# A change to a kernel

A Trainium2 kernel in Tile for eight cores. Each change is traced through the code before it is run; then its result is given, and at the end why.

## The inputs

From the reference program:

~~~python
kernel_name = 'mk_xattn_ffn_d1_seqx_r8_21a750'
~~~

The reference program's inputs, by name, type and shape, before any split over the cores:

~~~text
x: bfloat16 [16, 128, 256]
ctx_2048: bfloat16 [16, 128, 256]
L0_xattn_Wq: bfloat16 [256, 256]
L0_xattn_Wk: bfloat16 [64, 256]
L0_xattn_Wv: bfloat16 [64, 256]
L0_xattn_Wfc: bfloat16 [256, 256]
L0_xattn_bfc: bfloat16 [256]
L0_ffn_w_router: bfloat16 [256, 16]
L0_ffn_we1: bfloat16 [16, 256, 128]
L0_ffn_we3: bfloat16 [16, 256, 128]
L0_ffn_we2: bfloat16 [16, 128, 256]
L0_ffn_ws1: bfloat16 [256, 512]
L0_ffn_ws3: bfloat16 [256, 512]
L0_ffn_ws2: bfloat16 [512, 256]
~~~

## The kernel

This version passes the check below.

~~~python
from contextlib import ExitStack
from concourse import bass, libnrt, mybir
BF = mybir.dt.bfloat16
F32 = mybir.dt.float32
ACT = mybir.ActivationFunctionType
ALU = mybir.AluOpType
AX = mybir.AxisListType
ENG = mybir.EngineType
CORES = ("core_a", "core_b", "hbm")
D = 256
E = 16
SHIFT = 32.0
def input_shard_spec():
    return {
        "x": (CORES, None, None),
        "ctx_2048": (CORES, None, None),
    }
def kernel(tc, ins, outs):
    nc = tc.nc
    out = outs[0]
    with (
        tc.sbuf_pool(name="const", bufs=1) as cp,
        tc.sbuf_pool(name="work", bufs=2) as wp,
        tc.psum_pool(name="sm", bufs=2) as psm,
        tc.psum_pool(name="avp", bufs=1) as pav,
        tc.psum_pool(name="flp", bufs=1) as pfl,
        ExitStack() as late,
    ):
        early = ExitStack()
        pbig = early.enter_context(tc.psum_pool(name="big", bufs=2))
        ph = []
        def ctile(shape, dt, name):
            return cp.tile(shape, dt, name=name)
        xt = ctile([128, 2, D], BF, "xt")
        ct = ctile([128, 2, D], BF, "ct")
        wq = ctile([128, 2, D], BF, "wq")
        wk = ctile([64, D], BF, "wk")
        wv = ctile([64, D], BF, "wv")
        wfc = ctile([128, 2, D], BF, "wfc")
        bfc = ctile([128, D], BF, "bfc")
        wr = ctile([128, 2, E], BF, "wr")
        we1 = ctile([128, E, 2, 128], BF, "we1")
        we3 = ctile([128, E, 2, 128], BF, "we3")
        we2 = ctile([128, E, D], BF, "we2")
        ws1 = ctile([128, 2, 512], BF, "ws1")
        ws3 = ctile([128, 2, 512], BF, "ws3")
        ws2 = ctile([128, 4, D], BF, "ws2")
        nc.sync.dma_start(out=xt[:, 0], in_=ins["x"][0])
        nc.scalar.dma_start(out=ct[:], in_=ins["ctx_2048"][:].rearrange("b p d -> p b d"))
        nc.sync.dma_start(out=wk[:], in_=ins["L0_xattn_Wk"][:])
        nc.sync.dma_start(out=wq[:], in_=ins["L0_xattn_Wq"][:].rearrange("(t p) d -> p t d", p=128))
        nc.sync.dma_start(out=xt[:, 1], in_=ins["x"][1])
        nc.sync.dma_start(out=wv[:], in_=ins["L0_xattn_Wv"][:])
        ident = ctile([128, 128], BF, "ident")
        mk4 = ctile([128, 4, 4], F32, "mk4")
        mask = ctile([128, 4], F32, "mask")
        shift = ctile([128, 1], F32, "shift")
        nhalf = ctile([128, 1], F32, "nhalf")
        dummy = ctile([1, 1], F32, "dummy")
        vaug = ctile([128, 2, 8, 9], BF, "vaug")
        def dma_weights():
            nc.sync.dma_start(out=wfc[:], in_=ins["L0_xattn_Wfc"][:].rearrange("(t p) d -> p t d", p=128))
            nc.sync.dma_start(out=bfc[:], in_=ins["L0_xattn_bfc"][:].unsqueeze(0).broadcast_to([128, D]))
            nc.sync.dma_start(out=wr[:], in_=ins["L0_ffn_w_router"][:].rearrange("(p t) e -> p t e", t=2))
            nc.sync.dma_start(out=ws1[:], in_=ins["L0_ffn_ws1"][:].rearrange("(p t) h -> p t h", t=2))
            nc.sync.dma_start(out=ws3[:], in_=ins["L0_ffn_ws3"][:].rearrange("(p t) h -> p t h", t=2))
            nc.sync.dma_start(out=ws2[:], in_=ins["L0_ffn_ws2"][:].rearrange("(t p) d -> p t d", p=128))
            for q in range(4):
                es = slice(4 * q, 4 * q + 4)
                nc.sync.dma_start(out=we1[:, es], in_=ins["L0_ffn_we1"][es].rearrange("e (p t) h -> p e t h", t=2))
                nc.sync.dma_start(out=we3[:, es], in_=ins["L0_ffn_we3"][es].rearrange("e (p t) h -> p e t h", t=2))
                nc.sync.dma_start(out=we2[:, es], in_=ins["L0_ffn_we2"][es].rearrange("e p d -> p e d"))
        dma_weights()
        def w(shape, dt, tag, bufs=2):
            return wp.tile(shape, dt, name=tag, tag=tag, bufs=bufs)
        def sm(shape, dt, name):
            return psm.tile(shape, dt, name=name, tag="sm")
        def avt(shape, dt, name):
            return pav.tile(shape, dt, name=name, tag="av")
        zt = ctile([128, 512], BF, "zt")
        scr = []
        def fill(n, cols=128):
            if not scr:
                scr.append(pfl.tile([128, 512], F32, name="fill", tag="fill"))
            for _ in range(n):
                nc.tensor.matmul(scr[0][:, 0:cols], lhsT=zt[:, 0:128], rhs=zt[:, 0:cols], start=True, stop=True)
        def bn(src):
            st = w([128, 6], F32, "st")
            nc.vector.bn_stats(st[:], src)
            return st
        def aggr(st):
            mv = w([128, 2], F32, "mv")
            nc.vector.bn_aggr(mv[:], st[:])
            return mv
        def rstd(mv):
            rs = w([128, 1], F32, "rs")
            nc.vector.tensor_scalar_add(rs[:], mv[:, 1:2], 1e-5)
            nc.gpsimd.tensor_tensor(out=rs[:], in0=rs[:], in1=nhalf[:], op=ALU.pow)
            return rs
        def sub_mean(src, mv):
            xc = w([128, D], BF, "xc")
            nc.vector.tensor_scalar(out=xc[:], in0=src, scalar1=mv[:, 0:1], scalar2=None, op0=ALU.subtract)
            return xc
        def center(src, st):
            mv = aggr(st)
            rs = rstd(mv)
            return sub_mean(src, mv), rs
        def diag(rs):
            dg = w([128, 128], BF, "dg")
            nc.vector.tensor_scalar(out=dg[:], in0=ident[:], scalar1=rs[:], scalar2=None, op0=ALU.mult)
            return dg
        def flat(t):
            return t[:].rearrange("p a b -> p (a b)")
        ctT = ctile([128, 2, 2, 128], BF, "ctT")
        wkT = ctile([128, 2, 8, 4, 8], BF, "wkT")
        wvT = ctile([128, 2, 64], BF, "wvT")
        wqT = ctile([128, 2, 2, 128], BF, "wqT")
        wfcT = ctile([128, 2, 2, 128], BF, "wfcT")
        kTm = ctile([128, 2, 2, 4, 128], BF, "kTm")
        qT = ctile([128, 2, 2, 128], BF, "qT")
        mask_b = mask[:].unsqueeze(2).broadcast_to([128, 4, 128])
        def ctx_T(b):
            ps = sm([128, 2, 128], BF, "ctps") if b == 0 else avt([128, 2, 128], BF, "ctps")
            for kt in range(2):
                nc.tensor.transpose(ps[:, kt], ct[:, b, kt * 128:(kt + 1) * 128], ident[:])
            nc.scalar.copy(ctT[:, b], ps[:])
        def wk_T():
            ps = sm([128, 2, 64], BF, "wkps")
            for kt in range(2):
                nc.tensor.transpose(ps[:, kt], wk[:, kt * 128:(kt + 1) * 128], ident[0:64, 0:64])
            for kt in range(2):
                nc.vector.tensor_copy(wkT[:, kt], ps[:, kt].rearrange("p (g d) -> p g d", d=8)
                                      .unsqueeze(2).broadcast_to([128, 8, 4, 8]))
        def wv_T():
            ps = sm([128, 2, 64], BF, "wvps")
            for kt in range(2):
                nc.tensor.transpose(ps[:, kt], wv[:, kt * 128:(kt + 1) * 128], ident[0:64, 0:64])
            nc.vector.tensor_copy(wvT[:], ps[:])
        wqps = {}
        def wq_T(ft):
            ps = pbig.tile([128, 2, 128], BF, name="wqps", tag="big")
            for kt in range(2):
                nc.tensor.transpose(ps[:, kt], wq[:, ft, kt * 128:(kt + 1) * 128], ident[:])
            wqps[ft] = ps
        def wq_copy(ft):
            nc.scalar.copy(wqT[:, ft], wqps[ft][:])
        def wfc_T():
            scr.clear()
            ps = pfl.tile([128, 4, 128], BF, name="wfps", tag="fill")
            for i in range(4):
                nc.tensor.transpose(ps[:, i], wfc[:, i % 2, (i // 2) * 128:(i // 2 + 1) * 128], ident[:])
            nc.vector.tensor_copy(wfcT[:].rearrange("p a b c -> p (a b c)"), flat(ps))
        def v_proj(b):
            ps = sm([128, 64], F32, "vps")
            for kt in range(2):
                nc.tensor.matmul(ps[:], lhsT=ctT[:, b, kt], rhs=wvT[:, kt], start=kt == 0, stop=kt == 1)
            nc.vector.tensor_copy(vaug[:, b, :, 0:8], ps[:].rearrange("p (g d) -> p g d", d=8))
        def k_mm(ps, b, gs):
            for kt in range(2):
                nc.tensor.matmul(ps, lhsT=wkT[:, kt, gs * 4:(gs + 1) * 4].rearrange("p g r d -> p (g r d)"),
                                 rhs=ctT[:, b, kt], start=kt == 0, stop=kt == 1)
        kps0 = {}
        def k_proj0(gs):
            kps0[gs] = (avt if gs == 0 else sm)([128, 128], F32, "kps")
            k_mm(kps0[gs][:], 0, gs)
        def k_mask_dve(gs):
            nc.vector.tensor_tensor(out=kTm[:, 0, gs], in0=kps0[gs][:].unsqueeze(1).broadcast_to([128, 4, 128]),
                                    in1=mask_b, op=ALU.mult)
        def k_mask_act(gs, hh):
            nc.scalar.activation(out=kTm[:, 0, gs, hh], in_=kps0[gs][:], func=ACT.Copy, scale=mask[:, hh:hh + 1])
        def k_proj1():
            ps = avt([128, 2, 128], F32, "kps1")
            for gs in range(2):
                k_mm(ps[:, gs], 1, gs)
            kt1 = w([128, 2, 128], BF, "kt1", bufs=1)
            nc.vector.tensor_copy(kt1[:], ps[:])
            for gs in range(2):
                nc.gpsimd.tensor_tensor(out=kTm[:, 1, gs], in0=kt1[:, gs].unsqueeze(1).broadcast_to([128, 4, 128]),
                                        in1=mask_b, op=ALU.mult)
        xnTs = {}
        def xn_T(b, xc, dg):
            ps = sm([128, 2, 128], F32, "xnps")
            for kt in range(2):
                nc.tensor.matmul(ps[:, kt], lhsT=xc[:, kt * 128:(kt + 1) * 128], rhs=dg[:], start=True, stop=True)
            xnT = w([128, 2, 128], BF, "xnT")
            nc.vector.tensor_copy(xnT[:], ps[:])
            xnTs[b] = xnT
        def q_mm(ps, b, gs):
            for kt in range(2):
                nc.tensor.matmul(ps, lhsT=wqT[:, gs, kt], rhs=xnTs[b][:, kt], start=kt == 0, stop=kt == 1)
        def q_proj0(gs):
            ps = sm([128, 128], F32, "qps")
            q_mm(ps[:], 0, gs)
            nc.vector.tensor_copy(qT[:, 0, gs], ps[:])
        def q_proj1():
            ps = sm([128, 2, 128], F32, "qps1")
            for gs in range(2):
                q_mm(ps[:, gs], 1, gs)
            nc.vector.tensor_copy(qT[:, 1], ps[:])
        exs = {}
        avs = {}
        def scores(b, c):
            gs, gp = divmod(c, 2)
            sc = pbig.tile([128, 2, 4, 128], F32, name="sc", tag="big")
            for hh in range(4):
                for j in range(2):
                    r = 32 * (gp * 2 + j)
                    nc.tensor.matmul(sc[:, j, hh], lhsT=kTm[r:r + 32, b, gs, hh], rhs=qT[r:r + 32, b, gs],
                                     start=True, stop=True)
            ex = w([128, 8, 128], BF, "ex", bufs=8)
            nc.scalar.activation(out=flat(ex), in_=sc[:].rearrange("p a b c -> p (a b c)"), func=ACT.Exp,
                                 scale=8 ** -0.5, bias=shift[:])
            exs[b, c] = ex
        def av(b, c):
            if c == 0:
                avs[b] = [avt([128, 16, 9], F32, "av")]
            if c == 2:
                avs[b].append(sm([128, 16, 9], F32, "avB"))
            t, h0 = avs[b][c // 2], 8 * (c % 2)
            for j in range(2):
                for hh in range(4):
                    nc.tensor.matmul(t[:, h0 + j * 4 + hh], lhsT=exs[b, c][:, j * 4 + hh],
                                     rhs=vaug[:, b, c * 2 + j], start=True, stop=True)
        oTs = {}
        def attn_rec(b, part):
            nc.vector.reciprocal(recs[:, b, 16 * part:16 * part + 16], avs[b][part][:, :, 8])
        def attn_out(b, part):
            o = w([128, 16, 8], BF, f"o{part}")
            rec = recs[:, b, 16 * part:16 * part + 16]
            nc.vector.tensor_tensor(out=o[:], in0=avs[b][part][:, :, 0:8],
                                    in1=rec.unsqueeze(2).broadcast_to([128, 16, 8]), op=ALU.mult)
            os_[b, part] = o
        os_ = {}
        recs = ctile([128, 2, 32], F32, "recs")
        clamped = ctile([128, 2, 32], F32, "clamped")
        fine = ctile([128, 1], F32, "fine")
        onec = ctile([128, 1], F32, "onec")
        flag = ctile([1, 1], mybir.dt.int32, "flag")
        def guard_a():
            nc.gpsimd.tensor_scalar(out=clamped[:], in0=recs[:], scalar1=1e-25, scalar2=1e30, op0=ALU.max, op1=ALU.min)
        def guard_b():
            nc.vector.scalar_tensor_tensor(out=clamped[:], in0=clamped[:], scalar=1.0, in1=recs[:], op0=ALU.mult,
                                           op1=ALU.is_equal, accum_out=fine[:])
        def guard_c():
            ps = pfl.tile([1, 1], F32, name="flps", tag="fill")
            nc.tensor.matmul(ps[:], lhsT=fine[:], rhs=onec[:], start=True, stop=True)
            nc.vector.tensor_scalar(out=flag[:], in0=ps[:], scalar1=8192.0, scalar2=None, op0=ALU.not_equal)
        ops_ = {}
        def attn_T(b, gs):
            ops_[b] = sm([128, 128], BF, "ops")
            nc.tensor.transpose(ops_[b][:], os_[b, gs][:].rearrange("p a b -> p (a b)"), ident[:])
        def oT_copy(b, gs):
            oTs[b, gs] = w([128, 128], BF, f"oT{gs}")
            nc.vector.tensor_copy(oTs[b, gs][:], ops_[b][:])
        xTs, cws, fpss = {}, {}, {}
        xs = [ctile([128, D], F32, f"x1{b}") for b in range(2)]
        def fc_pre(b):
            fps = sm([128, D], F32, "fps")
            nc.tensor.matmul(fps[:], lhsT=ident[:], rhs=xt[:, b], start=True, stop=False)
            nc.tensor.matmul(fps[:], lhsT=ident[:], rhs=bfc[:], start=False, stop=False)
            fpss[b] = fps
        def fc(b, kt):
            nc.tensor.matmul(fpss[b][:], lhsT=oTs[b, kt][:], rhs=wfcT[:, kt].rearrange("p a b -> p (a b)"),
                             start=False, stop=kt == 1)
        def x1_copy(b):
            (nc.vector.tensor_copy if b == 0 else nc.scalar.copy)(xs[b][:], fpss[b][:])
        x2ps_ = {}
        def x2_T(b, xc, dg):
            ps = sm([128, 2, 128], F32, "x2ps")
            for kt in range(2):
                nc.tensor.matmul(ps[:, kt], lhsT=xc[:].rearrange("p (k t) -> p k t", t=2)[:, :, kt], rhs=dg[:],
                                 start=True, stop=True)
            x2ps_[b] = ps
        def xT_copy(b):
            xT = w([128, 2, 128], BF, "xT")
            nc.vector.tensor_copy(xT[:], x2ps_[b][:])
            xTs[b] = xT
        rt = {}
        lpss = {}
        def router_mm(b):
            lps = pfl.tile([128, E], F32, name="lps", tag="fill")
            for kt in range(2):
                nc.tensor.matmul(lps[:], lhsT=xTs[b][:, kt], rhs=wr[:, kt], start=kt == 0, stop=kt == 1)
            lpss[b] = lps
        def r_max(b):
            m8 = w([128, 8], F32, "m8")
            nc.vector.max(m8[:], lpss[b][:])
            rt[b, "m8"] = m8
        def r_th(b):
            nhm = w([128, 1], F32, "nhm")
            nc.vector.tensor_scalar_mul(nhm[:], rt[b, "m8"][:, 0:1], -0.5)
            th = w([128, E], F32, "th")
            nc.scalar.activation(out=th[:], in_=lpss[b][:], func=ACT.Tanh, scale=0.5, bias=nhm[:])
            nc.vector.memset(rt[b, "m8"][:, 4:8], 3e38)
            rt[b, "th"] = th
        def r_mr(b):
            mr = w([128, E], F32, "mr")
            nc.vector.match_replace(mr[:], rt[b, "m8"][:], lpss[b][:], -3e38)
            rt[b, "mr"] = mr
        def r_den(b):
            den = w([128, E], F32, "den")
            nc.vector.tensor_scalar(out=den[:], in0=rt[b, "th"][:], scalar1=-1.0, scalar2=1.0, op0=ALU.mult, op1=ALU.add)
            rt[b, "den"] = den
        def r_rcp(b):
            den = rt[b, "den"]
            nc.vector.reciprocal(den[:], den[:])
        def r_ew(b):
            ew = w([128, E], F32, "ew")
            nc.vector.scalar_tensor_tensor(out=ew[:], in0=rt[b, "th"][:], scalar=1.0, in1=rt[b, "den"][:], op0=ALU.add,
                                           op1=ALU.mult)
            rt[b, "ew"] = ew
        def r_es(b):
            es = w([128, E], F32, "es")
            ssum = w([128, 1], F32, "ssum")
            nc.vector.scalar_tensor_tensor(out=es[:], in0=rt[b, "mr"][:], scalar=-3e38, in1=rt[b, "ew"][:],
                                           op0=ALU.is_equal, op1=ALU.mult, accum_out=ssum[:])
            rt[b, "es"] = es, ssum
        def r_sr(b):
            ssum = rt[b, "es"][1]
            nc.vector.reciprocal(ssum[:], ssum[:])
        def r_cw(b):
            es, ssum = rt[b, "es"]
            cw = w([128, E], BF, "cw")
            nc.vector.tensor_scalar(out=cw[:], in0=es[:], scalar1=ssum[:], scalar2=0.8, op0=ALU.mult, op1=ALU.mult)
            cws[b] = cw
        def cw_bcast(b):
            ps = pfl.tile([E, 128], BF, name="cwps", tag="fill")
            nc.tensor.transpose(ps[:], cws[b][:], ident[:])
            cwps_[b] = ps
        cwps_ = {}
        def cw_send(b):
            ps = cwps_[b]
            cwT = w([E, 128], BF, "cwT")
            nc.scalar.copy(cwT[:], ps[:])
            dr = tc.dram_tile([E, 128], BF, name=f"cwd{b}")
            nc.sync.dma_start(out=dr[:], in_=cwT[:])
            cb = w([128, E, 128], BF, "cb")
            nc.sync.dma_start(out=cb[:], in_=dr[:].unsqueeze(0).broadcast_to([128, E, 128]))
            cbs[b] = cb
        gts, yps_, cbs = {}, {}, {}
        ys = [ctile([128, D], BF, f"y{b}") for b in range(2)]
        order = [(b, q) for b in range(2) for q in range(-1, 4)]
        sls = {}
        hps = {}
        def Hmm(i, v):
            b, q = order[i]
            hp = ph[0].tile([128, 4, 128], F32, name="hp", tag="hp")
            for u in range(4):
                for kt in range(2):
                    lw = (ws1, ws3)[v][:, kt, u * 128:(u + 1) * 128] if q < 0 else (we1, we3)[v][:, 4 * q + u, kt]
                    nc.tensor.matmul(hp[:, u], lhsT=lw, rhs=xTs[b][:, kt], start=kt == 0, stop=kt == 1)
            hps[i, v] = hp
        def Ha(i, v):
            b, q = order[i]
            t = w([128, 512], BF, ("sl", "h3")[v], bufs=4)
            nc.scalar.activation(out=t[:], in_=flat(hps[i, v]), func=(ACT.Silu, ACT.Copy)[v],
                                 scale=0.2 if v and q < 0 else 1.0)
            sls[i, v] = t
        def H(i):
            for v in range(2):
                Hmm(i, v)
                Ha(i, v)
        def G(i):
            sl, h3 = sls[i, 0], sls[i, 1]
            g1 = w([128, 4, 128], BF, "g1", bufs=10)
            nc.vector.tensor_tensor(out=flat(g1), in0=h3[:], in1=sl[:], op=ALU.mult)
            gts[i] = g1
        def M(i):
            b, q = order[i]
            g = w([128, 4, 128], BF, "g", bufs=8)
            nc.vector.tensor_tensor(out=g[:], in0=gts[i][:], in1=cbs[b][:, 4 * q:4 * q + 4], op=ALU.mult)
            gts[i] = g
        def O(i):
            b, q = order[i]
            first, last = q < 0, q == 3
            if first and b not in yps_:
                yps_[b] = (avt, sm)[b]([128, D], F32, "yps")
            for u in range(4):
                rw = ws2[:, u] if q < 0 else we2[:, 4 * q + u]
                nc.tensor.matmul(yps_[b][:], lhsT=gts[i][:, u], rhs=rw, start=first and u == 0,
                                 stop=last and u == 3)
        def Y(b):
            nc.vector.tensor_tensor(out=ys[b][:], in0=yps_[b][:], in1=xs[b][:], op=ALU.add)
        def attn_max(b):
            t = pfl.tile([128, 32, 9], F32, name="avm", tag="fill")
            avs[b] = [t[:, 0:16], t[:, 16:32]]
            for g in range(8):
                gs, r = g // 4, 32 * (g % 4)
                sc = sm([128, 4, 128], F32, "scm")
                nc.tensor.matmul(flat(sc), lhsT=qT[r:r + 32, b, gs], rhs=kTm[r:r + 32, b, gs].rearrange("p h k -> p (h k)"),
                                 start=True, stop=True)
                mx = w([128, 4], F32, "mx")
                nc.vector.tensor_reduce(out=mx[:], in_=sc[:], axis=AX.X, op=ALU.max)
                df = w([128, 4, 128], F32, "df")
                nc.vector.tensor_tensor(out=df[:], in0=sc[:], in1=mx[:].unsqueeze(2).broadcast_to([128, 4, 128]),
                                        op=ALU.subtract)
                exm = w([128, 4, 128], BF, "exm")
                nc.scalar.activation(out=flat(exm), in_=flat(df), func=ACT.Exp, scale=8 ** -0.5)
                pt = ph[0].tile([128, 4, 128], BF, name="pt", tag="hp")
                for hh in range(4):
                    nc.tensor.transpose(pt[:, hh], exm[:, hh], ident[:])
                exT = w([128, 4, 128], BF, "exT")
                nc.vector.tensor_copy(exT[:], pt[:])
                for hh in range(4):
                    nc.tensor.matmul(t[:, g * 4 + hh], lhsT=exT[:, hh], rhs=vaug[:, b, g], start=True, stop=True)
        def redo(b):
            attn_max(b)
            for gs in range(2):
                attn_rec(b, gs)
                attn_out(b, gs)
                attn_T(b, gs)
                oT_copy(b, gs)
            fc_pre(b)
            fc(b, 0)
            fc(b, 1)
            mv = w([128, 2], F32, "mv")
            nc.vector.bn_aggr(mv[:], bn(fpss[b][:])[:])
            rs = w([128, 1], F32, "rs")
            nc.vector.tensor_scalar_add(rs[:], mv[:, 1:2], 1e-5)
            nc.scalar.activation(out=rs[:], in_=rs[:], func=ACT.Sqrt)
            nc.vector.reciprocal(rs[:], rs[:])
            xc = w([128, D], BF, "xc")
            nc.vector.tensor_scalar(out=xc[:], in0=fpss[b][:], scalar1=mv[:, 0:1], scalar2=None, op0=ALU.subtract)
            x1_copy(b)
            x2_T(b, xc, diag(rs))
            xT_copy(b)
            router_mm(b)
            for f in (r_max, r_th, r_mr, r_den, r_rcp, r_ew, r_es, r_sr, r_cw):
                f(b)
            cb = w([128, E, 128], BF, "cb")
            for j in range(4):
                ps = sm([128, 4, 128], F32, "cbps")
                for u in range(4):
                    e = 4 * j + u
                    nc.tensor.matmul(ps[:, u], lhsT=cws[b][:, e:e + 1].broadcast_to([128, 128]), rhs=ident[:],
                                     start=True, stop=True)
                nc.scalar.copy(cb[:, 4 * j:4 * j + 4], ps[:])
            cbs[b] = cb
            for i in range(5 * b, 5 * b + 5):
                H(i)
                G(i)
                if order[i][1] >= 0:
                    M(i)
                O(i)
            Y(b)
        with tc.manual_schedule(engines={ENG.PE, ENG.Activation, ENG.DVE, ENG.Pool}):
            nc.gpsimd.memset(ident[:], 0.0)
            nc.gpsimd.affine_select(out=ident[:], in_=ident[:], compare_op=ALU.not_equal, fill=1.0,
                                    base=0, pattern=[[-1, 128]], channel_multiplier=1)
            nc.gpsimd.memset(mk4[:], 1.0)
            nc.gpsimd.affine_select(out=mk4[:], in_=mk4[:], compare_op=ALU.is_ge, fill=0.0,
                                    base=0, pattern=[[-32, 4], [-8, 4]], channel_multiplier=1)
            nc.gpsimd.affine_select(out=mk4[:], in_=mk4[:], compare_op=ALU.is_ge, fill=0.0,
                                    base=7, pattern=[[32, 4], [8, 4]], channel_multiplier=-1)
            nc.vector.memset(dummy[:], 0.0)
            nc.vector.memset(zt[:], 0.0)
            fill(5, 512)
            fill(1)
            nc.scalar.activation(out=dummy[:], in_=dummy[:], func=ACT.Exp)
            nc.vector.memset(nhalf[:], -0.5)
            nc.vector.memset(shift[:], -SHIFT)
            nc.gpsimd.memset(onec[:], 1.0)
            nc.vector.memset(vaug[:], 1.0)
            nc.vector.tensor_reduce(out=mask[:], in_=mk4[:].rearrange("p g h -> p h g"), axis=AX.X, op=ALU.add)
            xc0, rs0 = center(xt[:, 0], bn(xt[:, 0]))
            ctx_T(0)
            wk_T()
            fill(4)
            dg0 = diag(rs0)
            k_proj0(0)
            fill(1)
            st1 = bn(xt[:, 1])
            xn_T(0, xc0, dg0)
            wq_T(0)
            wq_T(1)
            k_proj0(1)
            fill(2)
            k_mask_act(0, 0)
            k_mask_act(0, 1)
            wq_copy(0)
            k_mask_act(0, 2)
            k_mask_act(0, 3)
            q_proj0(0)
            wq_copy(1)
            k_mask_dve(1)
            fill(2)
            ctx_T(1)
            scores(0, 0)
            q_proj0(1)
            xc1, rs1 = center(xt[:, 1], st1)
            scores(0, 1)
            wv_T()
            k_proj1()
            fill(8)
            v_proj(0)
            dg1 = diag(rs1)
            scores(0, 2)
            fill(3)
            xn_T(1, xc1, dg1)
            v_proj(1)
            wfc_T()
            scores(0, 3)
            q_proj1()
            av(0, 0)
            av(0, 1)
            attn_rec(0, 0)
            attn_out(0, 0)
            av(0, 2)
            scores(1, 0)
            av(0, 3)
            attn_rec(0, 1)
            attn_T(0, 0)
            oT_copy(0, 0)
            attn_out(0, 1)
            scores(1, 1)
            fill(2)
            fc_pre(0)
            attn_T(0, 1)
            oT_copy(0, 1)
            scores(1, 2)
            fc(0, 0)
            fc(0, 1)
            st = bn(fpss[0][:])
            mv = aggr(st)
            rs = rstd(mv)
            xc = sub_mean(fpss[0][:], mv)
            x1_copy(0)
            fill(4)
            av(1, 0)
            scores(1, 3)
            av(1, 1)
            nc.scalar.activation(out=dummy[:], in_=dummy[:], func=ACT.Silu)
            fill(9)
            dg = diag(rs)
            x2_T(0, xc, dg)
            xT_copy(0)
            attn_rec(1, 0)
            av(1, 2)
            fill(2)
            router_mm(0)
            r_max(0)
            attn_out(1, 0)
            r_th(0)
            early.close()
            ph.append(late.enter_context(tc.psum_pool(name="hpool", bufs=4)))
            Hmm(0, 0)
            Ha(0, 0)
            av(1, 3)
            r_mr(0)
            attn_rec(1, 1)
            Hmm(0, 1)
            Ha(0, 1)
            attn_T(1, 0)
            r_den(0)
            attn_out(1, 1)
            r_rcp(0)
            oT_copy(1, 0)
            r_ew(0)
            Hmm(1, 0)
            Ha(1, 0)
            attn_T(1, 1)
            fc_pre(1)
            r_es(0)
            oT_copy(1, 1)
            r_sr(0)
            r_cw(0)
            Hmm(1, 1)
            fc(1, 0)
            fc(1, 1)
            cw_bcast(0)
            cw_send(0)
            Ha(1, 1)
            st = bn(fpss[1][:])
            G(0)
            H(2)
            mv = aggr(st)
            rs = rstd(mv)
            xc = sub_mean(fpss[1][:], mv)
            x1_copy(1)
            G(1)
            O(0)
            H(3)
            guard_a()
            dg = diag(rs)
            x2_T(1, xc, dg)
            xT_copy(1)
            G(2)
            Hmm(4, 0)
            Ha(4, 0)
            router_mm(1)
            r_max(1)
            r_th(1)
            r_mr(1)
            Hmm(4, 1)
            Ha(4, 1)
            r_den(1)
            r_rcp(1)
            r_ew(1)
            r_es(1)
            r_sr(1)
            r_cw(1)
            H(5)
            G(3)
            G(4)
            guard_b()
            Hmm(6, 0)
            Ha(6, 0)
            cw_bcast(1)
            cw_send(1)
            Hmm(6, 1)
            Ha(6, 1)
            G(5)
            M(1)
            O(5)
            guard_c()
            O(1)
            H(7)
            G(6)
            M(2)
            O(2)
            H(8)
            G(7)
            M(3)
            O(3)
            M(4)
            H(9)
            O(4)
            G(8)
            M(6)
            M(7)
            O(6)
            M(8)
            O(7)
            G(9)
            M(9)
            O(8)
            O(9)
            rv = nc.values_load(flag[0:1, 0:1], engines=[ENG.PE, ENG.Activation, ENG.DVE], min_val=0, max_val=1)
            with tc.If(rv == 0) as cond:
                Y(0)
                Y(1)
            with cond.Else():
                for b in range(2):
                    redo(b)
        everys = [ctile([128, 8, D], BF, f"every{b}") for b in range(2)]
        ov = out[:].rearrange("(r b) p d -> b p r d", b=2)
        with tc.collective(replica_groups=[list(range(8))], shared_outs=[everys[0][:], everys[1][:]], sems=2) as cc:
            for b in range(2):
                for arm in tc.SwitchCoreId([ENG.Pool, ENG.SP], n=128):
                    me = arm.logical % 8
                    base = arm.logical - me
                    phys = [libnrt.logical_to_physical_core_id(base + r, arm.node_id_4, trn_type="TRN2")
                            for r in range(8)]
                    masks = [libnrt.get_dma_mask_from_physical(p, phys[0]) for p in phys]
                    if me == 0:
                        cc.wait_entry_barrier(synchronizes=[everys[b][:]])
                        cc.wait_inc(cc.sems[b], sum(bin(m).count("1") for m in masks[1:]), acquire=[everys[b][:]])
                        nc.sync.dma_start(out=ov[b][:, 1:8], in_=everys[b][:, 1:8])
                        nc.sync.dma_start(out=ov[b][:, 0], in_=ys[b][:])
                    else:
                        dst = libnrt.PhysicalAddress.from_phys(phys[0], node_id=arm.node_id_4)
                        cc.remote_dma(everys[b][:, me], ys[b][:], remote_sem=cc.sems[b], pid=dst.pnc,
                                      routing_id=dst.rid, dma_engine_mask=masks[me])
~~~

## The check

Each version is built for the chip and then run in the instruction-level simulator with its race detector on. The run must end, and the outputs must be finite and agree with the reference within bounds. A version can fail by a data race, a semaphore race, a deadlock, NaN or inf, wrong values, a read of memory that it has not written, or a refusal by the build. The simulator fills memory that was never written with NaN and refuses most reads of bytes that still belong to an earlier tile. Tile gives a tile its slot at its first write; tiles of one tag take their slots in the order in which the code first writes them, while other ready work may be reordered; a deadlock over slots is found when the kernel is built.

## Change 1, to the kernel above

~~~diff
--- before.py
+++ after.py
@@ -621,12 +621,17 @@
             H(8)
             G(7)
             M(3)
+            M(4)
+            rv = nc.values_load(flag[0:1, 0:1], engines=[ENG.PE, ENG.Activation, ENG.DVE], min_val=0, max_val=1)
             O(3)
-            M(4)
-            H(9)
             O(4)
             G(8)
             M(6)
+            with tc.If(rv == 2) as cond:
+                Y(0)
+            with cond.Else():
+                redo(0)
+            H(9)
             M(7)
             O(6)
             M(8)
@@ -635,13 +640,10 @@
             M(9)
             O(8)
             O(9)
-            rv = nc.values_load(flag[0:1, 0:1], engines=[ENG.PE, ENG.Activation, ENG.DVE], min_val=0, max_val=1)
-            with tc.If(rv == 0) as cond:
-                Y(0)
+            with tc.If(rv == 2) as cond:
                 Y(1)
             with cond.Else():
-                for b in range(2):
-                    redo(b)
+                redo(1)
         everys = [ctile([128, 8, D], BF, f"every{b}") for b in range(2)]
         ov = out[:].rearrange("(r b) p d -> b p r d", b=2)
         with tc.collective(replica_groups=[list(range(8))], shared_outs=[everys[0][:], everys[1][:]], sems=2) as cc:
~~~

### Trace

1. The diff, hunk by hunk.
 - Hunk 1: M(4) moves ahead of O(3). `values_load` of `flag` moves up beside it. A new `tc.If(rv == 2)` holding Y(0), with `redo(0)` in its Else, sits after M(6). H(9) moves behind that If. Touched, among others: tags g, cb, xT, hp, sl, h3, g1, sm, fill, av.
 - Hunk 2: the load at the end goes, the last If also tests `rv == 2`, and its branches are Y(1) and `redo(1)`.

2. Which branch runs? `flag` comes from `op0=ALU.not_equal`, so it is 0 or 1, and `rv == 2` is false. Both Else branches therefore run on every core. Results now come from `redo`, which the earlier test entered only when the flag was 1. So `redo` must be correct in itself, and safe with batch 1 half done.

3. Is `flag` written before the load? `guard_c()` stands between O(5) and O(1), well ahead of M(4). Its matmul reads `fine`, which `guard_b` wrote; the DVE then writes `flag` under that name. No later instruction is needed for it, so the earlier load closes no cycle.

4. PSUM sums to 2 (sm) + 1 (av) + 1 (fill) + 4 (hp) = 8 banks, unchanged. At `redo(0)`, `yps_[1]` is held: O(5) opened it in an sm slot, and O(6) to O(9) follow the If. One sm slot remains. Does `redo(0)` need two at once?
 - Each `scm` is finished by the reduce and the subtract before the next one is needed.
 - `ops` ends at `oT_copy`.
 - `fps` ends at `x1_copy(b)`, which precedes `x2_T`.
 - `x2ps` ends at `xT_copy`, and each `cbps` ends at its copy.
 One slot suffices.

5. Does `redo(0)` clear the open `yps_[1]` sum? A starting matmul clears written-bits over its own bank and quadrants, as the Trainium skill's PSUM page states. `redo(0)` writes the other sm bank, fill, hp and av. The `yps_[1]` bank is untouched, so O(6) still adds. `yps_[0]` in av is restarted by O(0) with `start=first and u == 0`, after O(4) has closed the old sum ahead of the If.

6. fill has one slot. `flps` is done at `flag`; `avm` lasts to `attn_out(0, 1)`; `lps` follows in `router_mm(0)`. hp: H(8) is drained by Ha before the If, so `pt` and the five redone H calls find slots.

7. cb has two slots: `cbs[0]` and `cbs[1]`. `redo(0)` writes a third. The last reader of the old `cbs[0]` is M(4), now before the If; `cbs[1]` stays for M(7) to M(9). With M(4) in front the third cb takes the first slot. `redo(1)` writes the fourth after M(9). This closes.

8. xT has two slots. H(9) now follows `redo(0)` and reads `xTs[1]`. The redo's `xT_copy(0)` needs a slot; the old `xTs[0]` was last read by H(4), so that one is free. `xTs[1]` survives, and `redo(1)` replaces it after H(9).

9. g1 has ten slots. G(0) to G(8) make nine, the redo five more: writes 10 to 14. Write 11 reuses G(0), and writes 12 to 14 take slots of earlier tiles, all consumed. The live ones, G(7) and G(8), are not needed for reuse; G(9) is write 15, over a tile already consumed. g has eight: M(1) to M(4) and M(6) make five; the redo's four take slots 5, 6, 7 and 0, the last freed by O(1). M(6)'s tile keeps slot 4 until O(6). sl and h3: G(8) has read `sls[8]`, and H(9) comes before G(9).

10. Is `redo` right in its values? `attn_max` writes head `g * 4 + hh`, the same index as 16·part + h0 + 4j + hh in `av`. The maximum is subtracted per query and head, and the ones column of `vaug` gives the sum. `cws[b][:, e:e+1]` broadcast as lhsT against `ident` yields cw per token on every partition, the layout M reads. Sqrt plus reciprocal replaces the power. DVE operations take at most one PSUM tensor, as in `df` (`sc` with `mx`).

11. `xs[0]` and `recs` are rewritten; the guards read `recs` earlier in DVE order, so the tracked write follows. `redo` uses no Pool work and no DMA, which suits the three engines of `rv`. Whether the builder objects to comparing 2 with a value bounded by 1 is not in the printed lines.

12. No fault was found. The riskiest access is the third cb written beside live `cbs[1]`, closed by M(4) moved before the If; next is `yps_[1]` held open, closed by the one-slot use of sm. The forecast is a pass, with residual risk in `redo` now being executed.

Verdict before the run: it passes the check (chance of passing: 77 in 100).

### Result

The version deadlocked.

~~~text
concourse.bass_interp.DeadlockException: Deadlock detected!
Tile scm_910 (needed by I-907, BassTileConditionalBlock from kernel.py::630) is waiting for a slot of tag 'sm' of pool 'sm' (bufs=2); only 1 of that tag's slots is held (by yps_813), but this control-flow block can't start until as many are free as its body uses.
If the tiles on a line above must be live at the same time, raise bufs= for their tag or give some of them another tag.
Core 0, ins I-1297, InstMatmult from kernel.py::351 deadlocked waiting for instruction I-907, BassTileConditionalBlock from kernel.py::630 to start in instruction I-1297
Core 0, ins I-1297, InstMatmult from kernel.py::351 deadlocked waiting for instruction I-1277, InstMatmult from kernel.py::351 to start in instruction I-1297
Core 0, ins I-1298, InstMatmult from kernel.py::351 deadlocked waiting for instruction I-1297, InstMatmult from kernel.py::351 to start in instruction I-1298
Core 0, ins I-1301, InstMatmult from kernel.py::351 deadlocked waiting for instruction I-1277, InstMatmult from /opt
~~~

## Trying a fix

The message says that the conditional block I-907 cannot start: `scm_910`, its tile of tag sm (bufs=2), lacks the free slots that the body uses, and `yps_813` holds one. Step 4 counted one live redo tile at a time, but the block reserves its slots before it starts. `O(5)` opens `yps_[1]` in sm before the new If. Its matmuls in `O(6)` to `O(9)` come after that If in PE order, and `Y(1)` comes later still; `redo(0)` never touches it. So the block waits for a slot released only behind the block. The placing of the first If between `O(5)` and `O(6)` set this off. PSUM has no spare bank for a third sm slot, so a repair has to open `yps_[1]` after the block. The last message line is cut.

~~~diff
--- before.py
+++ after.py
@@ -612,5 +612,4 @@
             G(5)
             M(1)
-            O(5)
             guard_c()
             O(1)
@@ -632,4 +631,5 @@
             with cond.Else():
                 redo(0)
+            O(5)
             H(9)
             M(7)
~~~

Both sm slots are then free at the first block. `G(5)` keeps its g1 slot across the block beside `G(7)` and `G(8)`: three held of ten, with five used by the body. Tags cb and xT hold one slot each and the body writes one. hp, sl and h3 are drained. The last block itself uses `yps_[1]`, as the passing version's block does. The remaining risk is a second reservation or a value fault in `redo`, hidden until now. Chance of passing: 80 in 100.

The patched version passed the check.

The pass confirms that with `yps_[1]` opened behind the first If the build ends and both `redo` arms run within bounds; the patched version was not run on a chip. It cures the fault for the check and keeps both Ifs, giving up the matmuls of `O(5)` ahead of the block. "a repair has to open `yps_[1]` after the block" is too strong: another way is to let `redo` draw its sm tiles from the four-slot hp tag, of which no slot is held at the first If.

## Why change 1 failed

The rule comes from the message: a conditional block needs, for each tag, as many free slots at its start as its body uses; slots already held by tiles that the body itself uses likely count too. The passing kernel also had `yps_[1]` live at its one If. There O(9) had already run, and every remaining use of that tile was inside the block itself; this is likely what protected it, as the builder's count for that case is not printed.

On a chip. The build stops while the instructions are being ordered, so no program exists and nothing reaches a chip.

The trace in hindsight. Step 4 went wrong. It found the right tile, "`yps_[1]` is held", then closed with "One slot suffices." That assumed a block already started, whose tiles could take and return a single slot in turn. Whether the block could start was not asked. `scm` is drawn eight times in `attn_max` from a two-slot tag. Setting the block's need against the holder and its last use would have exposed the cycle to anyone knowing the start rule.

Step 6's hp check holds: with H(8) drained and H(9) moved behind the If, no hp tile is held when the block starts. Step 11 has a slip without effect: it puts the guards' reads of `recs` in DVE order, while `guard_a` runs on Pool and only `guard_b` is on the DVE. Step 12 listed the held `yps_[1]` as "closed by the one-slot use of sm", repeating the error. The counts of g1 and g in step 9 hold, and so does the cb order in step 7. In the patched version the final If still starts with `yps_[1]` held, and it passed: `redo(1)` and Y(1) use that tile inside the block.

To carry over. When a conditional block is moved to the middle of a Tile kernel, compare the slots its body uses of each tag with the slots free at its start or already held by tiles that the body itself uses; where these are too few, check that the missing ones are not released only by work after the block.
